# A change to a kernel

A Trainium2 kernel in raw Bass. Each change is traced through the code before it is run; then its result is given, and at the end why.

## The inputs

From the reference program:

~~~python
kernel_name = 'mk_decoder_preln_d1_seqx_r2_47ac77'
~~~

The reference program's inputs, by name, type and shape:

~~~text
x: float32 [16, 224, 512]
ctx_1024: float32 [16, 750, 512]
mask_1x1xSxS2_fk1: float32 [1, 1, 224, 750]
L0_attn_norm_w: float32 [512]
L0_attn_W_in: float32 [512, 2048]
L0_attn_conv_w: float32 [1024, 4]
L0_attn_conv_b: float32 [1024]
L0_attn_W_x: float32 [1024, 96]
L0_attn_W_dt: float32 [64, 1024]
L0_attn_b_dt: float32 [1024]
L0_attn_A_log: float32 [1024, 16]
L0_attn_D: float32 [1024]
L0_attn_W_out: float32 [1024, 512]
L0_xattn_Wq: float32 [512, 512]
L0_xattn_bq: float32 [512]
L0_xattn_Wk: float32 [512, 512]
L0_xattn_bk: float32 [512]
L0_xattn_Wv: float32 [512, 512]
L0_xattn_bv: float32 [512]
L0_xattn_Wo: float32 [512, 512]
L0_xattn_bo: float32 [512]
L0_ffn_w1: float32 [2048, 512]
L0_ffn_b1: float32 [2048]
L0_ffn_w2: float32 [512, 2048]
L0_ffn_b2: float32 [512]
~~~

## The kernel

This version passes the check below. Parts that the changes do not touch are left out, as marked.

~~~python
from contextlib import ExitStack
import numpy as np
import concourse.bass as bass
from concourse import mybir
P = 128
F32 = mybir.dt.float32
F32R = mybir.dt.float32r
ALU = mybir.AluOpType
ACT = mybir.ActivationFunctionType
AX_X = mybir.AxisListType.X
BANK = 512
EPS = 1e-5
NEG_INF_SCALE = -1e9
LOG1P_SMALL = 2.0 ** -8
class Memory:
    def __init__(self, nc, stack, prefix):
        self.nc, self.stack, self.prefix = nc, stack, prefix
    def sbuf(self, name, shape, dtype=F32):
        return self.stack.enter_context(self.nc.sbuf_tensor(self.prefix + name, shape, dtype))
    def arena(self, name, shape):
        self.sbuf(name, shape)
        return self.nc.sbuf_base - int(np.prod(shape[1:])) * 4
    def inside(self, name, shape, start, dtype=F32):
        return self.nc.alloc_sbuf_tensor_at(self.prefix + name, shape, dtype, offset=start)
    def psum(self, name, shape):
        return self.stack.enter_context(self.nc.psum_tensor(self.prefix + name, shape, F32))
# ... lines 27 to 33 left out
class Steps:
    def __init__(self, engine, sem):
        self.engine, self.sem, self.count = engine, sem, 0
    def after(self, instruction):
        instruction.then_inc(self.sem, 1)
        self.count += 1
    def settle(self):
        self.engine.wait_ge(self.sem, self.count)
class Shared:
    def __init__(self, mem, D, F):
        start = mem.arena("shared", [P, D // P, F])
        row = 4 * F
        self.w_in = [mem.inside(f"w_in{i}", [P, D // P, 2 * P], start + i * row // 2) for i in range(2)]
        self.kv_out = [mem.inside(f"kv_out{i}", [P, D], start + (4 + i) * row // 4) for i in range(2)]
        self.piece = mem.inside("piece", [P, D], start + 6 * row // 4)
        self.small = start + 7 * row // 4
        self.wv = mem.inside("wv", [P, D // P, D], start + 2 * row)
        self.ctx = [mem.inside(f"ctx{i}", [P, D // P, 250], start + (6 + i) * row // 2) for i in range(2)]
# ... lines 52 to 76 stand in the diff
    engine = steps.engine
    steps.after(engine.tensor_tensor(tmp, guess, guess, ALU.mult))
    steps.settle()
    steps.after(engine.tensor_tensor(tmp, tmp, value, ALU.mult))
    steps.settle()
    steps.after(engine.tensor_scalar(tmp, tmp, -0.5, 1.5, ALU.mult, ALU.add))
    steps.settle()
    return engine.tensor_tensor(out, tmp, guess, ALU.mult)
def mamba_phase(nc, t, x1_dram, bc_dram, du_dram, k_dram, v_dram, wsum, ident, shared, early):
    B, L, D = t["x"].shape
    TT = L // 2
    KD = D // P
    DI = t["W_out"].shape[0]
    M = DI // P
    R = t["W_dt"].shape[0]
    N = bc_dram.shape[1] // 2
# ... lines 93 to 95 left out
    TAPS = t["conv_w"].shape[1]
# ... lines 97 to 100 left out
    SLOTS = G4 * M
# ... lines 102 to 105 left out
    XS = 4
    AHEAD = 5
    WINS = len(shared.w_in)
    KC = 125
    CHUNKS = t["ctxT"].shape[2] // KC
    WIDE = 2 * KC
# ... lines 112 to 114 left out
    OUTS = len(shared.kv_out)
    LAST = M - 2
    SCALE = float(D // 16) ** -0.5
    assert TT <= P and 2 * L <= BANK and R + 2 * N <= P and CHUNK <= 2 * BANK and R == 64 and DG == 32
    assert (B - 1) % ZS == 0 and (B - 1) % XS == XS - 1
    pe, act, dve, pool, sp = nc.tensor, nc.scalar, nc.vector, nc.gpsimd, nc.sync
    with ExitStack() as stack:
        mem = Memory(nc, stack, "a_")
# ... lines 123 to 126 left out
        w_x, w_dt, h, hT, conv, du = (early[name] for name in ("w_x", "w_dt", "h", "scan_hT", "conv", "du"))
# ... lines 128 to 135 left out
        xt = [*(early[f"scan_xt{i}"] for i in range(XS - 1)), mem.sbuf("xt3", [TT, 2, D])]
        stats = mem.sbuf("stats", [TT, 2, 6])
        mv = mem.sbuf("mv", [TT, 2, 2])
        squares = mem.sbuf("squares", [TT, 2, 2])
        mean = mem.sbuf("mean", [TT, 2])
        guess = mem.sbuf("guess", [TT, 2, 2])
# ... lines 142 to 156 left out
        S = mem.semaphores(
            "weights", "w_out_in", "w_in0", "w_in1", "w_kv_in", "ctx0", "ctx1",
            "kv_ps", "kv", "kv_out0", "kv_out1",
            "xin0", "xin1", "xin2", "xin3", "xout0", "xout1", "xout2", "xout3", "piece", "bc_stored",
            "bc0", "bc1", "du_out", "rep0", "rep1", "rep2",
            "a_exp", "const", "log_small", "squares", "guess", "gain", "h", "res", "hT_ps", "hT", "x_ps", "z_ps",
# ... lines 163 to 170 left out
        ALL = B * SLOTS
        slots = range(-68, ALL + 50)
# ... lines 173 to 201 left out
        first = (16, 17, 18, 22, 24, 26, 28, 30, 31)
        usual = (1, 3, 5, 12, 14, 18, 20, 22, 24, 26, 30)
        last_but_one = (1, 3, 5, 12, 13, 14, 15, 16, 17, 18, 19, 20, 21, 22, 23, 24, 26, 28, 29, 30)
        last = (-1, 1, 2, 3, 5, 6, 7, 12, 13, 14, 15, 16, 17, 18, 19, 20, 21, 22, 23, 24)
# ... lines 206 to 209 left out
        for n, slot in enumerate(kv_slot):
# ... lines 211 to 214 left out
        bank_of = {}
# ... lines 216 to 230 left out
            def take_bank(unit, sem, value):
                bank = bank_of[unit] = turn[0] % BANKS
                turn[0] += 1
                if freed[bank] is not None:
                    pe.wait_ge(*freed[bank])
                freed[bank] = (S[sem], value)
                return bank
# ... lines 238 to 542 left out
            steps = Steps(dve, S["dve_step"])
# ... lines 544 to 613 left out
                dve.tensor_scalar(early["mask"][:], early["mask"][:], NEG_INF_SCALE, None, ALU.mult)
                dve.wait_ge(S["next_bq"], 16)
                dve.tensor_scalar(early["bq"][:], early["bq"][:], SCALE, None, ALU.mult)
# ... lines 617 to 620 left out
                    e = dve.tensor_scalar(early["ln"][:, i, :], early["xt0"][:, i, :], early["mv"][:, i, 0:1],
                                          early["rstd"][:, i:i + 1], ALU.subtract, ALU.mult)
# ... lines 623 to 640 left out
                    dve.tensor_scalar(a_neg[:], a_neg[:], -1.0, None, ALU.mult).then_inc(S["const"], 1)
# ... lines 642 to 656 left out
            steps = Steps(pool, S["pool_step"])
# ... lines 658 to 711 left out
                pool.tensor_scalar(early["var_eps"][:], early["mv"][:, :, 1], EPS, None, ALU.add).then_inc(S["next_var"], 1)
# ... lines 713 to 841 left out
        scalar_program()
        vector_program()
# ... lines 844 to 861 stand in the diff
    KD = D // P
    HEADS = 16
    DH = D // HEADS
    GROUP = P // DH
    GROUPS = HEADS // GROUP
    SLOTS = HEADS
    KC = 125
    CHUNKS = KEYS // KC
    HALF = KEYS // 2
    PAIRS = CHUNKS // 2
    SCALE = float(DH) ** -0.5
    N_ALL = B * SLOTS
    assert KC * CHUNKS == KEYS and CHUNKS % 2 == 0 and 2 * L <= BANK
    pe, act, dve, pool, sp = nc.tensor, nc.scalar, nc.vector, nc.gpsimd, nc.sync
    with ExitStack() as stack:
        mem = Memory(nc, stack, "b_")
        wq, wo, bq, mask, ln, hT = (early[name] for name in ("wq", "wo", "bq", "mask", "ln", "hT"))
        bv = mem.sbuf("bv", [P, KD])
        bv_wide = mem.sbuf("bv_wide", [P, KD, TT])
        bo = mem.sbuf("bo", [P, D])
        stats1, mv1, var_eps, guess, tmp, rstd = (early[n] for n in ("stats", "mv", "var_eps", "guess", "tmp", "rstd"))
# ... lines 883 to 885 left out
        xt = [early["xt0"], mem.sbuf("xt1", [TT, 2, D])]
        stats = mem.sbuf("stats", [TT, 2, 6])
        sc = [mem.sbuf(f"sc{i}", [TT, GROUP, KEYS]) for i in range(2)]
        half_min = mem.sbuf("half_min", [TT, 2, GROUP])
        nmax = mem.sbuf("nmax", [TT, 2, GROUP])
        esum = mem.sbuf("esum", [TT, 2, HEADS])
        rsum = mem.sbuf("rsum", [TT, 2, GROUP])
        rwide = mem.sbuf("rwide", [TT, 2, GROUP, DH])
# ... lines 894 to 909 stand in the diff
        def pairs_of(tile):
            return tile // PAIRS, tile % PAIRS
        def place(m, pair):
            first = m % 2 * 2 * CHUNKS + 4 * pair
# ... lines 914 to 916 left out
        def tensor_program():
            freed = [None, None]
            count = [0]
            def take_bank(unit, sem, value):
                bank = bank_of[unit] = count[0] % 2
                count[0] += 1
                if freed[bank] is not None:
                    pe.wait_ge(*freed[bank])
                freed[bank] = (S[sem], value)
                return bank
            def signal(unit, instruction):
                unit_of[unit] = unit_of.get("last", 0) + 1
                unit_of["last"] = unit_of[unit]
                instruction.then_inc(S["unit"], 1)
# ... lines 931 to 989 left out
            def weigh_v(b, g):
# ... lines 991 to 1001 left out
                mm.then_inc(S["pv"], 1)
            def out_proj(b, i):
                bank = take_bank(("o", b, i), "x2", 2 * b + i + 1)
                pe.wait_ge(S["oT"], GROUPS * (b + 1))
                for g in range(GROUPS):
# ... lines 1007 to 1016 stand in the diff
                    transpose_p(slot - 2, 0)
                for b in range(B):
# ... lines 1019 to 1025 left out
                for b in range(B):
# ... lines 1027 to 1030 left out
                    if 6 <= at < 6 + SLOTS and (at - 6) % 4 == 0:
                        spread_sums(b * GROUPS + (at - 6) // 4)
                    if at == SLOTS + 4:
                        out_proj(b, 0)
                    if at == SLOTS + 7:
# ... lines 1036 to 1041 stand in the diff
                act.wait_ge(S["unit"], unit_of["q", b * GROUPS - 1, 0])
                act.activation(hT[:, 2 * part:2 * part + 2, :],
                               ups[:, bank_of["hT", b, part], 0:2 * L].rearrange("p (k l) -> p k l", k=2),
                               ACT.Copy).then_inc(S["hT"], 1)
# ... lines 1046 to 1050 left out
            def keep_q(G):
# ... lines 1052 to 1055 left out
                act.activation(q32[G % 2][:], ups[:, bank_of["q", G, 0], 0:L], ACT.Identity, bias=bq[:, g:g + 1],
                               scale=SCALE).then_inc(S["q32"], 1)
# ... lines 1058 to 1067 left out
            def keep_pT(m, pair):
# ... lines 1069 to 1072 left out
                act.activation(place(m, pair), transposed(tile), ACT.Copy).then_inc(S["pt_act"], 1)
            def keep_sums(G):
                act.wait_ge(S["unit"], unit_of["r", G, 0])
                if G:
                    act.wait_ge(S["oT"], G)
# ... lines 1078 to 1088 stand in the diff
                if ready and slot % 2 == 0:
                    exponential(2 * slot - 2)
# ... lines 1091 to 1094 left out
                for b in range(B):
                    at = slot - b * SLOTS
                    if at == -5 and b:
                        guess_rsqrt(b)
                    if at == -4 and b:
                        keep_hT(b, 0)
# ... lines 1101 to 1112 stand in the diff
                for i in range(2):
                    steps.after(dve.bn_stats(stats1[:, i, :], xt[b % 2][:, i, :]))
                steps.settle()
                if b >= 2:
                    dve.wait_ge(S["ln"], b - 1)
# ... lines 1118 to 1121 left out
            def normalise(b):
# ... lines 1123 to 1126 left out
                for i in range(2):
                    e = dve.tensor_scalar(ln[:, i, :], xt[b % 2][:, i, :], mv1[:, i, 0:1], rstd[:, i:i + 1],
                                          ALU.subtract, ALU.mult)
                e.then_inc(S["ln"], 1)
            def widen_bv():
                dve.wait_ge(S["bv_in"], 16)
# ... lines 1133 to 1139 stand in the diff
                cols = slice(half * HALF, (half + 1) * HALF)
                dve.wait_ge(S["s_ps"], n + 1)
# ... lines 1142 to 1145 left out
                for j in range(GROUP):
                    dve.tensor_tensor_reduce(
                        out=sc[block % 2][:, j, cols], in0=sps[0:TT, j, 0:HALF], in1=mask[:, block % 2, cols],
                        scale=-1.0, scalar=3.0e38, op0=ALU.add, op1=ALU.min,
# ... lines 1150 to 1176 left out
                dve.tensor_tensor(oT[b % 2][:, g, :], ups[:, bank_of["pv", G, 0], 0:L], rb[:],
                                  ALU.mult).then_inc(S["oT"], 1)
# ... lines 1179 to 1183 left out
            def row_stats(b):
                dve.wait_ge(S["x2"], 2 * (b + 1))
                if b:
                    dve.wait_ge(S["stats"], b)
                for i in range(2):
                    e = dve.bn_stats(stats[:, i, :], xt[b % 2][:, i, :])
                e.then_inc(S["x2_read"], 1)
                dve.wait_ge(S["x2_read"], b + 1)
# ... lines 1192 to 1201 stand in the diff
                    at = slot - b * SLOTS
                    if 7 <= at < 7 + SLOTS and (at - 7) % 4 == 0:
# ... lines 1204 to 1218 left out
                for b in range(B):
                    at = slot - b * SLOTS
                    if at == SLOTS + 4:
# ... lines 1222 to 1227 stand in the diff
                pool.wait_ge(S["stats1"], b)
                if b >= 2:
                    pool.wait_ge(S["row_guess"], b - 1)
                pool.tensor_scalar(var_eps[:], mv1[:, :, 1], EPS, None, ALU.add).then_inc(S["row_var"], 1)
                pool.wait_ge(S["row_guess"], b)
                pool.wait_ge(S["row_var"], b)
# ... lines 1234 to 1239 stand in the diff
                else:
                    pool.wait_ge(S["bo"], 1)
                for i in range(2):
                    e = pool.tensor_tensor(xt[b % 2][:, i, :], xt[b % 2][:, i, :], bo[0:TT, :], ALU.add)
                e.then_inc(S["res"], 1)
            for slot in slots:
                for b in range(B):
                    at = slot - b * SLOTS
                    if at == -6 and b:
# ... lines 1249 to 1254 stand in the diff
                    sp.wait_ge(S[f"xout{b % 2}"], 16 * (b // 2))
                    sp.wait_ge(S["x2_read"], b - 1)
                sp.dma_start(xt[b % 2][:], x1_dram[b].rearrange("(i p) d -> p i d", p=TT)).then_inc(S[f"xin{b % 2}"], 16)
            def load_k(b):
                if b >= 2:
                    sp.wait_ge(S["s_ps"], SLOTS * (b - 1))
                sp.dma_start(keys[b % 2][:], k_dram[b]).then_inc(S[f"k{b % 2}"], 16)
            def store_x2(b):
# ... lines 1263 to 1269 stand in the diff
                if b >= 2:
                    sp.wait_ge(S["pv"], GROUPS * (b - 1))
# ... lines 1272 to 1280 stand in the diff
                        load_k(b)
                    if at == -8 and b:
                        load_x1(b)
                    if at == -4 and b:
                        load_v(b)
# ... lines 1286 to 1303 stand in the diff
    STEPS = B * L // T
    KD = D // P
# ... lines 1306 to 1364 stand in the diff
                    for part in range(2):
                        mm = pe.matmul(fps[:, n % 3, 0:T], s1[:, k, f * P:(f + 1) * P], hT[c % 2][part][:, k, :],
                                       start=(k == 0 and part == 0), stop=(k == KD - 1 and part == 1))
                mm.then_inc(S["f_ps"], 1)
# ... lines 1369 to 1395 stand in the diff
                engine.wait_ge(S["o_tile"], TILES * (c + 1))
# ... lines 1397 to 1454 stand in the diff
                if n > LAG:
                    after_second(dve, n - LAG - 1)
                dve.tensor_copy(gT[n % (LAG + 1)][0][:], g32[n % 2][:]).then_inc(S["g_hi"], 1)
            def scale_out(c):
                for i in range(TILES):
                    m = c * TILES + i
                    dve.wait_ge(S["o_tile"], m + 1)
                    if m >= 2:
                        dve.wait_ge(S["sum"], m - 1)
                    dve.tensor_tensor(prod[m % 2][:], ops[:, i, :], alpha2_row[:],
                                      ALU.mult).then_inc(S["prod"], 1)
            for slot in slots:
                if 0 <= slot < ALL:
# ... lines 1468 to 1483 stand in the diff
            def split_g(n):
                hi, lo = gT[n % (LAG + 1)]
                pool.wait_ge(S["g_hi"], n + 1)
                pool.tensor_tensor(lo[:], g32[n % 2][:], hi[:].bitcast(F32), ALU.subtract).then_inc(S["g_lo"], 1)
            def add_out(c):
                pool.wait_ge(S["res"], c + 1)
                for i in range(TILES):
                    m = c * TILES + i
                    pool.wait_ge(S["prod"], m + 1)
                    pool.tensor_tensor(xt[c % 3][:, i, :], xt[c % 3][:, i, :], prod[m % 2][:],
                                       ALU.add).then_inc(S["sum"], 1)
            for slot in slots:
                if 0 <= slot < ALL:
# ... lines 1497 to 1503 stand in the diff
        def sync_program():
            def load_x2(c):
# ... lines 1506 to 1514 stand in the diff
                    if at == -12:
                        load_x2(c)
                    if at == FT + LAG - 1:
# ... lines 1518 to 1534 stand in the diff
    B, L, D = t["x"].shape
    TT = L // 2
    N = (t["W_x"].shape[1] - t["W_dt"].shape[0]) // 2
    F = t["w1"].shape[0]
    x1_dram = nc.dram_tensor("x1_scratch", (B, L, D), F32).ap()
    x2_dram = nc.dram_tensor("x2_scratch", (B, L, D), F32).ap()
    mv_dram = nc.dram_tensor("mv_scratch", (B, L, 2), F32).ap()
    bc_dram = nc.dram_tensor("bc_scratch", (B, 2 * N, L), F32).ap()
    du_dram = nc.dram_tensor("du_scratch", (B, P, t["W_out"].shape[0] // P, 2, L), F32).ap()
    k_dram = nc.dram_tensor("k_scratch", (B, P, D // P, t["ctxT"].shape[2]), F32).ap()
    v_dram = nc.dram_tensor("v_scratch", (B, t["ctxT"].shape[2], D), F32).ap()
    with ExitStack() as stack:
        mem = Memory(nc, stack, "")
        ident = mem.sbuf("ident", [P, P])
# ... lines 1549 to 1558 stand in the diff
    def columns(a):
        return np.asarray(a).reshape(-1, P).T
# ... lines 1561 to 1570 left out
    arrays = {"x": i["x"], "ctxT": i["ctx_1024"].transpose(0, 2, 1), "mask": i["mask_1x1xSxS2_fk1"][0, 0],
              "ident": np.eye(P, dtype=np.float32), "fold": np.tile(np.eye(32, dtype=np.float32), (4, 1)), **mamba, **xattn, **ffn}
# ... lines 1573 to 1580 left out
~~~

## The check

Each version is built for the chip and then run in the instruction-level simulator with its race detector on. The run must end, and the outputs must be finite and agree with the reference within bounds. A version can fail by a data race, a semaphore race, a deadlock, NaN or inf, wrong values, a read of memory that it has not written, or a refusal by the build. The simulator fills memory that was never written with NaN and refuses most reads of bytes that still belong to an earlier tile. The race detector takes semaphore waits and drains, with what follows from them, as order. Queue order serves between TensorE's matmuls and transposes, except in the row-tile case below; on another engine it does not order a compute instruction's write after an earlier compute instruction's read, whatever the distance. It also counts as data races, when nothing orders them, two engines on one PSUM bank and 32-partition quadrant, reads included; two matmuls from different row tiles of one tiling mode into one bank and quadrant; and two Pool instructions in which different Q7 cores both read or both write the same 16 partitions, the cores being counted from each operand's start partition. A wait on an engine's compute instruction covers its earlier compute instructions. Most reads of SBUF or PSUM bytes last written under another tensor's name are refused, padding included.

## Change 1, to the kernel above

~~~diff
--- before.py
+++ after.py
@@ -52,25 +52,35 @@
         self.beside_ctx = start + 4 * row - 96
         self.raw_1, self.s1 = mem.inside("raw_w1", [P, D // P, F], start), mem.inside("s1", [P, D // P, F], start, F32R)
 class Early:
-    def __init__(self, mem, L, D, DI, R, N, KEYS, KC=125):
-        TT, KD, M = L // 2, D // P, DI // P
+    def __init__(self, mem, L, D, DI, R, N, KEYS, F, KC=125):
+        TT, KD, M, FT = L // 2, D // P, DI // P, F // P
         scan = (("w_x", [P, M, R + 2 * N]), ("w_dt", [R + 1, DI]), ("h", [TT, 2, D]), ("scan_hT", [P, KD, L]),
                 ("conv", [P, M, L]), ("du", [P, M, 2, L]), ("zs1", [P, M, L]), ("zs2", [P, M, L]),
                 *((f"scan_xt{i}", [TT, 2, D]) for i in range(3)))
-        attention = (("keys0", [P, KD, KEYS]), ("wq", [P, KD, D]), ("mask", [TT, 2, KEYS]), ("xt0", [TT, 2, D]),
-                     ("ln", [TT, 2, D]), ("hT", [P, KD, L]), ("bq", [P, KD]), ("mv", [TT, 2, 2]), ("var_eps", [TT, 2]),
-                     ("guess", [TT, 2]), ("tmp", [TT, 2]), ("rstd", [TT, 2]), ("stats", [TT, 2, 6]),
-                     ("v0", [KC, KEYS // KC, D]), ("wo", [P, KD, D]))
+        attention = (("keys0", [P, KD, KEYS]), ("v0", [KC, KEYS // KC, D]), ("wq", [P, KD, D]), ("xt0", [TT, 2, D]),
+                     ("ln", [TT, 2, D]), ("hT", [P, KD, L]), ("mask", [TT, 2, KEYS]), ("bq", [P, KD]), ("mv", [TT, 2, 2]),
+                     ("var_eps", [TT, 2]), ("guess", [TT, 2]), ("tmp", [TT, 2]), ("rstd", [TT, 2]), ("stats", [TT, 2, 6]),
+                     ("wo", [P, KD, D]), ("b1", [P, FT]), ("alpha1", [P, FT]), ("b2", [P, D]), ("alpha2_row", [P, D]))
         def words(shape):
             return -(-int(np.prod(shape[1:])) // 8) * 8
         sizes = [sum(words(shape) for _, shape in group) for group in (scan, attention)]
-        self.start = mem.arena("early", [P, max(sizes)])
-        self.tiles = {}
+        start = mem.arena("early", [P, max(sizes)])
+        self.tiles, place = {}, {}
         for group in (scan, attention):
-            at = self.start
+            at = start
             for name, shape in group:
-                self.tiles[name] = mem.inside("early_" + name, shape, at)
+                self.tiles[name], place[name] = mem.inside("early_" + name, shape, at), at
                 at += 4 * words(shape)
+        row = 4 * D
+        assert 4 * KEYS * KD >= 5 * row and KEYS // KC >= 6 and place["wo"] + KD * row >= place["hT"] + 8 * row
+        for name, shape, at, dtype in (
+            ("x_0", [P, 4, D], place["keys0"], F32), ("x_1", [P, 4, D], place["hT"], F32),
+            ("x_2", [P, 4, D], place["hT"] + 4 * row, F32), ("rows", [P, 4, D], place["v0"], F32),
+            ("rowsT_hi", [P, KD, 4 * P], place["wq"], F32R), ("rowsT_lo", [P, KD, 4 * P], place["xt0"], F32R),
+            *((f"{name}_w2_{i}", [P, D], at, dtype) for name, dtype in (("raw", F32), ("sign", F32R))
+              for i, at in enumerate((place["keys0"] + 4 * row, place["v0"] + 4 * row, place["v0"] + 5 * row))),
+        ):
+            self.tiles[name] = mem.inside("early_" + name, shape, at, dtype)
     def __getitem__(self, name):
         return self.tiles[name]
 def newton_rsqrt(steps, out, guess, value, tmp):
@@ -844,18 +854,7 @@
         gpsimd_program()
         sync_program()
         mem.end()
-def rstd_of_rows(act, steps, mem, S, mv, rstd):
-    dve = steps.engine
-    rows, tiles, _ = mv.shape
-    var_eps, guess, tmp = (mem.sbuf(n, [rows, tiles]) for n in ("row_var", "row_guess", "row_tmp"))
-    dve.tensor_scalar(var_eps[:], mv[:, :, 1], EPS, None, ALU.add).then_inc(S["row_var"], 1)
-    act.wait_ge(S["row_var"], 1)
-    act.activation(guess[:], var_eps[:], ACT.Ln).then_inc(S["row_log"], 1)
-    act.wait_ge(S["row_log"], 1)
-    act.activation(guess[:], guess[:], ACT.Exp, scale=-0.5).then_inc(S["row_guess"], 1)
-    dve.wait_ge(S["row_guess"], 1)
-    newton_rsqrt(steps, rstd[:], guess[:], var_eps[:], tmp[:]).then_inc(S["rstd"], 1)
-def attention_phase(nc, t, x1_dram, x2_dram, k_dram, v_dram, mv_dram, mv2, ident, shared, early):
+def attention_phase(nc, t, x1_dram, x2_dram, k_dram, v_dram, mv_dram, mv2, row_mv, wsum, ident, shared, early):
     B, D, KEYS = t["ctxT"].shape
     L = x1_dram.shape[1]
     TT = L // 2
@@ -894,16 +893,32 @@
         pT = [mem.sbuf(f"pT{i}", [KC, 2, GROUP * CHUNKS, TT]) for i in range(2)]
         rb = mem.sbuf("rb", [P, L])
         oT = [mem.sbuf(f"oT{i}", [P, GROUPS, L]) for i in range(2)]
+        x2_var, x2_guess, x2_tmp = (mem.sbuf(name, [TT, 2]) for name in ("x2_var", "x2_guess", "x2_tmp"))
+        alpha2 = mem.sbuf("alpha2", [P, KD])
+        diag = mem.sbuf("diag", [P, KD, P])
+        ones = mem.sbuf("ones", [P, P])
+        last_w2 = mem.arena("last_w2", [P, D])
+        raw_w2 = [*(early[f"raw_w2_{i}"] for i in range(3)), mem.inside("raw_w2_3", [P, D], last_w2)]
+        s2 = [*(early[f"sign_w2_{i}"] for i in range(3)), mem.inside("sign_w2_3", [P, D], last_w2, F32R)]
+        alpha1, alpha2_row, b1, b2 = (early[name] for name in ("alpha1", "alpha2_row", "b1", "b2"))
+        rows_in, rows, rowsT = early["x_0"], early["rows"], (early["rowsT_hi"], early["rowsT_lo"])
+        F = t["w1"].shape[0]
+        FT = F // P
+        T = 4 * P
+        LAST = (B - 1) * SLOTS
+        ROWS_AT = (LAST + 13, LAST + 15, LAST + 16, LAST + 17)
         sps = mem.psum("sps", [P, 4, BANK])
         tps = mem.psum("tps", [P, 2, BANK])
         ups = mem.psum("ups", [P, 2, BANK])
         S = mem.semaphores(
-            "bv_in", "rows", "w1_in", "k0", "k1",
+            "bv_in", "bo_in", "w1_in", "k0", "k1",
             "xin0", "xin1", "xout0", "xout1", "stats1", "row_var", "row_log", "row_guess", "rstd",
             "ln", "res", "unit", "hT", "q32", "v0", "v1", "bv", "bo",
             "s_ps", "ttr", "nmax", "exp", "t_ps", "pt_act", "pt_dve",
-            "rwide", "rb", "pv", "oT", "x2", "x2_read", "stats", "stats_out", "dve_step", "pool_step")
-        slots = range(-6, B * SLOTS + SLOTS // 2 + 1)
+            "rwide", "rb", "pv", "oT", "x2", "x2_read", "stats", "stats_out", "dve_step", "pool_step",
+            "x2_var", "x2_log", "x2_guess", "x2_rstd", "biases", "const", "alpha2", "alpha2_row", "s1", "mv_in0", "mv_in1",
+            "rows_in", "w2_in", "w2", "rows", "rows_hi", "rows_lo", "f_ps")
+        slots = range(-6, B * SLOTS + SLOTS // 2 + 2)
         unit_of, bank_of = {}, {}
         def loads(b):
             return b // 2 + b % 2
@@ -1007,10 +1022,33 @@
                     mm = pe.matmul(ups[0:TT, bank, :], oT[b % 2][:, g, i * TT:(i + 1) * TT], wo[:, g, :],
                                    start=(g == 0), stop=(g == GROUPS - 1))
                 signal(("o", b, i), mm)
+            def spread_alpha():
+                bank = take_bank("alpha", "alpha2_row", 1)
+                pe.wait_ge(S["const"], KD + 1)
+                for k in range(KD):
+                    mm = pe.matmul(ups[:, bank, k * P:(k + 1) * P], ones[:], diag[:, k, :], start=True, stop=True)
+                signal("alpha", mm)
+            def transpose_rows(k):
+                bank = take_bank(("rows", k), "rows_lo", k + 1)
+                pe.wait_ge(S["rows"], 1)
+                for i in range(4):
+                    mm = pe.transpose(ups[:, bank, i * P:(i + 1) * P], rows[:, i, k * P:(k + 1) * P], ident[:])
+                signal(("rows", k), mm)
+            def hidden(f):
+                pe.wait_ge(S["s1"], KD)
+                pe.wait_ge(S["rows_lo"], KD)
+                pe.wait_ge(S["ttr"], GROUP * N_ALL)
+                for k in range(KD):
+                    for part in range(2):
+                        mm = pe.matmul(sps[:, f, 0:T], shared.s1[:, k, f * P:(f + 1) * P], rowsT[part][:, k, :],
+                                       start=(k == 0 and part == 0), stop=(k == KD - 1 and part == 1))
+                mm.then_inc(S["f_ps"], 1)
             for slot in slots:
                 before = 2 <= slot <= N_ALL + 1
                 if slot == 3:
                     value_bias()
+                if slot == 8:
+                    spread_alpha()
                 if 0 <= slot < N_ALL:
                     scores(slot)
                 if before:
@@ -1036,6 +1074,11 @@
                         out_proj(b, 1)
                 if before:
                     transpose_p(slot - 2, 2)
+                if slot in ROWS_AT:
+                    transpose_rows(ROWS_AT.index(slot))
+            for f in range(3):
+                hidden(f)
+            pe.wait_ge(S["f_ps"], 3)
         def scalar_program():
             def keep_hT(b, part):
                 act.wait_ge(S["unit"], unit_of["hT", b, part])
@@ -1078,11 +1121,25 @@
                 act.activation(rb[:], ups[:, bank_of["r", G, 0], 0:L], ACT.Copy).then_inc(S["rb"], 1)
             def sign_w1(k):
                 act.wait_ge(S["w1_in"], 16)
-                act.activation(shared.s1[:, k, :], shared.raw_1[:, k, :], ACT.Sign)
+                act.activation(shared.s1[:, k, :], shared.raw_1[:, k, :], ACT.Sign).then_inc(S["s1"], 1)
+            def sign_w2(i):
+                act.wait_ge(S["w2_in"], 16 * 4)
+                act.activation(s2[i][:], raw_w2[i][:], ACT.Sign).then_inc(S["w2"], 1)
+            def guess_rsqrt_x2(b):
+                act.wait_ge(S["x2_var"], b + 1)
+                act.activation(x2_guess[:], x2_var[:], ACT.Ln).then_inc(S["x2_log"], 1)
+                act.wait_ge(S["x2_log"], b + 1)
+                act.activation(x2_guess[:], x2_guess[:], ACT.Exp, scale=-0.5).then_inc(S["x2_guess"], 1)
+            def keep_rows(k):
+                act.wait_ge(S["unit"], unit_of["rows", k])
+                act.wait_ge(S["unit"], unit_of["q", B * GROUPS - 1, 0])
+                act.activation(rowsT[0][:, k, :], ups[:, bank_of["rows", k], :], ACT.Copy).then_inc(S["rows_hi"], 1)
             for slot in slots:
                 before = 2 <= slot <= N_ALL + 1
                 if slot - 3 * SLOTS in range(KD):
                     sign_w1(slot - 3 * SLOTS)
+                if slot - LAST - 10 in range(4):
+                    sign_w2(slot - LAST - 10)
                 ready = 1 <= slot <= N_ALL
                 if before:
                     keep_pT(slot - 2, 0)
@@ -1101,12 +1158,17 @@
                         keep_hT(b, 1)
                     if 6 <= at < 6 + SLOTS and (at - 6) % 4 == 0:
                         keep_sums(b * GROUPS + (at - 6) // 4)
+                    if at == SLOTS + 9:
+                        guess_rsqrt_x2(b)
                 if ready:
                     exponential(2 * slot - 1 - slot % 2)
                 if before:
                     keep_pT(slot - 2, 2)
                 if ready and slot % 2:
                     exponential(2 * slot - 1)
+                if slot in ROWS_AT:
+                    keep_rows(ROWS_AT.index(slot))
+            act.preload_act_table_set("gelu_and_others")
         def vector_program(steps):
             def stats_of_x1(b):
                 dve.wait_ge(S[f"xin{b % 2}"], 16 * loads(b))
@@ -1133,7 +1195,7 @@
                 dve.tensor_copy(bv_wide[:], bv[:].unsqueeze(2).broadcast_to([P, KD, TT])).then_inc(S["bv"], 1)
             def fold_bv():
                 dve.wait_ge(S["unit"], unit_of["bv"])
-                dve.wait_ge(S["rows"], 16)
+                dve.wait_ge(S["bo_in"], 16)
                 dve.tensor_tensor(bo[0:TT, :], bo[0:TT, :], ups[0:TT, bank_of["bv"], :], ALU.add).then_inc(S["bo"], 1)
             def negate_and_mask(n):
                 block, half = n // 2, n % 2
@@ -1192,10 +1254,40 @@
                 for i in range(2):
                     e = dve.bn_aggr(mv2[:, 2 * b + i, :], stats[:, i, :])
                 e.then_inc(S["stats"], 1)
+            def scales():
+                dve.tensor_scalar(alpha1[:], wsum[:, 0:FT], 1.0 / D, None, ALU.mult)
+                dve.tensor_reduce(alpha2[:], wsum[:, FT:].rearrange("p (r c) -> p r c", c=F // D), AX_X,
+                                  ALU.add).then_inc(S["alpha2"], 1)
+                dve.wait_ge(S["alpha2"], 1)
+                for k in range(KD):
+                    dve.tensor_scalar(diag[:, k, :], ident[:], alpha2[:, k:k + 1], 1.0 / F, ALU.mult,
+                                      ALU.mult).then_inc(S["const"], 1)
+                dve.memset(ones[:], 1.0).then_inc(S["const"], 1)
+            def keep_alpha():
+                dve.wait_ge(S["unit"], unit_of["alpha"])
+                dve.tensor_copy(alpha2_row[:], ups[:, bank_of["alpha"], 0:D]).then_inc(S["alpha2_row"], 1)
+            def normalise_rows():
+                dve.wait_ge(S["rows_in"], 16)
+                dve.wait_ge(S["mv_in0"], 16)
+                dve.wait_ge(S["pv"], GROUPS * (B - 1))
+                for i in range(4):
+                    e = dve.tensor_scalar(rows[:, i, :], rows_in[:, i, :], row_mv[:, i, 0:1], row_mv[:, i, 1:2],
+                                          ALU.subtract, ALU.mult)
+                e.then_inc(S["rows"], 1)
+            def split_rows(k):
+                dve.wait_ge(S["rows_hi"], k + 1)
+                dve.wait_ge(S["unit"], unit_of["hT", B - 1, 1])
+                dve.wait_ge(S["xout0"], 16 * (B // 2))
+                dve.tensor_tensor(rowsT[1][:, k, :], ups[:, bank_of["rows", k], :], rowsT[0][:, k, :].bitcast(F32),
+                                  ALU.subtract).then_inc(S["rows_lo"], 1)
             for slot in slots:
                 before = 2 <= slot <= N_ALL + 1
                 if slot == 2:
                     widen_bv()
+                if slot == 6:
+                    scales()
+                if slot == 9:
+                    keep_alpha()
                 if slot == 5:
                     fold_bv()
                 for b in range(B):
@@ -1222,6 +1314,10 @@
                         add_residual(b, 0)
                     if at == SLOTS + 7:
                         add_residual(b, 1)
+                if slot == LAST + 11:
+                    normalise_rows()
+                if slot in ROWS_AT:
+                    split_rows(ROWS_AT.index(slot))
         def gpsimd_program():
             steps = Steps(pool, S["pool_step"])
             def rsqrt_of_rows(b):
@@ -1234,6 +1330,14 @@
                 if b >= 2:
                     pool.wait_ge(S["ln"], b - 1)
                 newton_rsqrt(steps, rstd[:], guess[:], var_eps[:], tmp[:]).then_inc(S["rstd"], 1)
+            def rsqrt_of_x2(b):
+                pool.wait_ge(S["stats"], b + 1)
+                if b:
+                    pool.wait_ge(S["x2_guess"], b)
+                pool.tensor_scalar(x2_var[:], mv2[:, 2 * b:2 * b + 2, 1], EPS, None, ALU.add).then_inc(S["x2_var"], 1)
+                pool.wait_ge(S["x2_guess"], b + 1)
+                pool.wait_ge(S["x2_var"], b + 1)
+                newton_rsqrt(steps, mv2[:, 2 * b:2 * b + 2, 1], x2_guess[:], x2_var[:], x2_tmp[:]).then_inc(S["x2_rstd"], 1)
             def add_bo(b):
                 if b:
                     pool.wait_ge(S["ln"], b)
@@ -1249,6 +1353,8 @@
                         rsqrt_of_rows(b)
                     if at == -6:
                         add_bo(b)
+                    if at == SLOTS + 8:
+                        rsqrt_of_x2(b)
         def sync_program():
             def load_x1(b):
                 if b >= 2:
@@ -1263,7 +1369,7 @@
                 sp.wait_ge(S["x2"], 2 * (b + 1))
                 sp.dma_start(x2_dram[b].rearrange("(i p) d -> p i d", p=TT), xt[b % 2][:]).then_inc(S[f"xout{b % 2}"], 16)
             def store_stats(b):
-                sp.wait_ge(S["stats"], b + 1)
+                sp.wait_ge(S["x2_rstd"], b + 1)
                 sp.dma_start(mv_dram[b].rearrange("(i p) c -> p i c", p=TT),
                              mv2[:, 2 * b:2 * b + 2, :]).then_inc(S["stats_out"], 16)
             def load_v(b):
@@ -1272,9 +1378,30 @@
                 sp.dma_start(v[b % 2][:], v_dram[b].rearrange("(c p) d -> p c d", p=KC)).then_inc(S[f"v{b % 2}"], 16)
             def load_w1():
                 sp.dma_start(shared.raw_1[:], t["w1T"].rearrange("(k p) f -> p k f", p=P)).then_inc(S["w1_in"], 16)
+            def load_mv(first, last, sem):
+                sp.wait_ge(S["stats_out"], 16 * -(-last * P // L))
+                sp.dma_start(row_mv[:, first:last, :],
+                             mv_dram.rearrange("b l c -> (b l) c").rearrange("(n p) c -> p n c", p=P)[:, first:last, :]
+                             ).then_inc(S[sem], 16)
+            def load_rows():
+                sp.wait_ge(S["s_ps"], SLOTS * (B - 1))
+                sp.dma_start(rows_in[:], x2_dram.rearrange("b l d -> (b l) d").rearrange("(n p) d -> p n d", p=P)[:, 0:4, :]
+                             ).then_inc(S["rows_in"], 16)
+            def load_w2():
+                sp.wait_ge(S["pv"], GROUPS * (B - 1))
+                for i in range(4):
+                    sp.dma_start(raw_w2[i][:], t["w2T"][i * P:(i + 1) * P, :]).then_inc(S["w2_in"], 16)
+            ready = (B - 1) * L // P
             for slot in slots:
                 if slot == 2 * SLOTS:
                     load_w1()
+                if slot == LAST - SLOTS:
+                    load_mv(0, 4, "mv_in0")
+                if slot == LAST + 4:
+                    load_rows()
+                    load_w2()
+                if slot == LAST + 9:
+                    load_mv(4, ready, "mv_in1")
                 for b in range(B):
                     at = slot - b * SLOTS
                     if at == -6 and b:
@@ -1286,18 +1413,23 @@
                     if at == SLOTS + 8:
                         store_x2(b)
                         store_stats(b)
+            sp.wait_ge(S["mv_in1"], 16)
             sp.wait_ge(S["stats_out"], 16 * B)
             for b in range(B - 2, B):
                 sp.wait_ge(S[f"xout{b % 2}"], 16 * (b // 2 + 1))
+            sp.wait_ge(S["biases"], 16 * 2)
         act.dma_start(bv[:], t["bv"]).then_inc(S["bv_in"], 16)
-        act.dma_start(bo[:], t["bo"].partition_broadcast(P)).then_inc(S["rows"], 16)
+        act.dma_start(bo[:], t["bo"].partition_broadcast(P)).then_inc(S["bo_in"], 16)
+        for dst, src in ((b1[:], t["b1"]), (b2[:], t["b2"].partition_broadcast(P))):
+            act.dma_start(dst, src).then_inc(S["biases"], 16)
         tensor_program()
         scalar_program()
         vector_program(Steps(dve, S["dve_step"]))
         gpsimd_program()
         sync_program()
         mem.end()
-def ffn_phase(nc, t, x2_dram, mv_dram, out, wsum, ident, shared, early):
+        return last_w2
+def ffn_phase(nc, t, x2_dram, mv_dram, out, row_mv, ident, shared, early, last_w2):
     B, L, D = x2_dram.shape
     TILES = 4
     T = TILES * P
@@ -1306,59 +1438,48 @@
     F = t["w1"].shape[0]
     FT = F // P
     LAG = 2
-    assert T <= BANK and D <= BANK and B * L % T == 0 and wsum.shape[1] == FT + F // D * KD
+    assert T <= BANK and D <= BANK and B * L % T == 0
     pe, act, dve, pool, sp = nc.tensor, nc.scalar, nc.vector, nc.gpsimd, nc.sync
     with ExitStack() as stack:
         mem = Memory(nc, stack, "c_")
         s1 = shared.s1
-        w2, s2 = mem.inside("raw_w2", [P, FT, D], early.start), mem.inside("s2", [P, FT, D], early.start, F32R)
-        b1 = mem.sbuf("b1", [P, FT])
-        b2 = mem.sbuf("b2", [P, D])
-        ones = mem.sbuf("ones", [P, P])
-        alpha1 = mem.sbuf("alpha1", [P, FT])
-        alpha2 = mem.sbuf("alpha2", [P, KD])
-        diag = mem.sbuf("diag", [P, KD, P])
-        alpha2_row = mem.sbuf("alpha2_row", [P, D])
-        mv = mem.sbuf("mv", [P, B * L // P, 2])
-        rstd = mem.sbuf("rstd", [P, B * L // P])
-        xt = [mem.sbuf(f"xt{i}", [P, TILES, D]) for i in range(3)]
-        ln = mem.sbuf("ln", [P, TILES, D])
-        hT = [[mem.sbuf(f"hT{i}_{n}", [P, KD, T], F32R) for n in ("hi", "lo")] for i in range(2)]
+        QUARTER = F // D
+        b1, b2, alpha1, alpha2_row = (early[name] for name in ("b1", "b2", "alpha1", "alpha2_row"))
+        places = [mem.arena(f"w2_{a}", [P, QUARTER, D]) for a in range(1, KD)]
+        w2 = [mem.inside(f"raw_w2_{a}", [P, QUARTER, D], place) for a, place in enumerate(places, 1)]
+        signs = [mem.inside(f"sign_w2_{a}", [P, QUARTER, D], place, F32R) for a, place in enumerate(places, 1)]
+        s2 = [*(early[f"sign_w2_{i}"][:] for i in range(3)), mem.inside("last_w2", [P, D], last_w2, F32R)[:],
+              *(tile[:, i, :] for tile in signs for i in range(QUARTER))]
+        xt = [early[f"x_{i}"] for i in range(3)]
+        ln = early["rows"]
+        hT = [[early["rowsT_hi"], early["rowsT_lo"]], [mem.sbuf(f"hT1_{n}", [P, KD, T], F32R) for n in ("hi", "lo")]]
         g32 = [mem.sbuf(f"g32_{i}", [P, T]) for i in range(2)]
         gT = [[mem.sbuf(f"gT{i}_{n}", [P, T], F32R) for n in ("hi", "lo")] for i in range(LAG + 1)]
         prod = [mem.sbuf(f"prod{i}", [P, D]) for i in range(2)]
+        fps = mem.psum("fps", [P, 3, BANK])
         tps = mem.psum("tps", [P, BANK])
-        fps = mem.psum("fps", [P, 3, BANK])
         ops = mem.psum("ops", [P, TILES, BANK])
         S = mem.semaphores(
-            "weights", *(f"w2_{a}" for a in range(KD)), "xin0", "xin1", "xin2", "xout0", "xout1", "xout2",
-            "mv_in", "row_var", "row_log", "row_guess", "rstd", "alpha1", "const", "alpha2_ps", "alpha2", "sign",
-            "ln", "res", "h_ps", "h_hi", "h_lo", "f_ps", "gelu", "g_hi", "g_lo", "o_ps", "o_tile", "prod", "sum",
-            "dve_step")
+            *(f"w2_{a}" for a in range(1, KD)), "xin0", "xin1", "xin2", "xout0", "xout1", "xout2", "mv_in", "sign", "ln", "res", "h_ps", "h_hi", "h_lo", "f_ps", "gelu", "g_hi", "g_lo", "o_ps", "o_tile", "prod", "sum")
         w2T = t["w2T"].rearrange("(a c p) d -> a p c d", p=P, c=F // D)
-        quarter = [slice(a * (F // D), (a + 1) * (F // D)) for a in range(KD)]
         x2_tiles = x2_dram.rearrange("b l d -> (b l) d").rearrange("(n p) d -> p n d", p=P)
         out_tiles = out.rearrange("b l d -> (b l) d").rearrange("(n p) d -> p n d", p=P)
-        slots = range(-12, STEPS * FT + LAG + 1)
+        slots = range(STEPS * FT + LAG + 1)
         ALL = STEPS * FT
+        MADE = 3
+        ready = (B - 1) * L // P
         def tensor_program():
-            pe.wait_ge(S["weights"], 16 * 2)
-            pe.wait_ge(S["const"], KD + 2)
-            for k in range(KD):
-                mm = pe.matmul(tps[:, k * P:(k + 1) * P], ones[:], diag[:, k, :], start=True, stop=True)
-            mm.then_inc(S["alpha2_ps"], 1)
-            pe.wait_ge(S["alpha2"], 1)
             def transpose_h(c, k):
-                pe.wait_ge(S["ln"], c + 1)
-                if c * KD + k:
-                    pe.wait_ge(S["h_lo"], c * KD + k)
+                pe.wait_ge(S["ln"], c)
+                if (c - 1) * KD + k:
+                    pe.wait_ge(S["h_lo"], (c - 1) * KD + k)
                 for i in range(TILES):
                     mm = pe.transpose(tps[:, i * P:(i + 1) * P], ln[:, i, k * P:(k + 1) * P], ident[:])
                 mm.then_inc(S["h_ps"], 1)
             def hidden(n):
                 c, f = n // FT, n % FT
                 if f == 0:
-                    pe.wait_ge(S["h_lo"], (c + 1) * KD)
+                    pe.wait_ge(S["h_lo"], c * KD)
                 if n >= 3:
                     pe.wait_ge(S["gelu"], n - 2)
                 for k in range(KD):
@@ -1369,27 +1490,29 @@
             def second(n):
                 c, f = n // FT, n % FT
                 pe.wait_ge(S["g_lo"], n + 1)
-                if c == 0 and f % (F // D) == 0:
-                    pe.wait_ge(S["sign"], f // (F // D) + 1)
+                if c == 0 and f and f % QUARTER == 0:
+                    pe.wait_ge(S["sign"], f // QUARTER)
                 for i in range(TILES):
                     if f == 0 and c:
                         pe.wait_ge(S["prod"], TILES * (c - 1) + i + 1)
                     for part in range(2):
-                        mm = pe.matmul(ops[:, i, :], gT[n % (LAG + 1)][part][:, i * P:(i + 1) * P], s2[:, f, :],
+                        mm = pe.matmul(ops[:, i, :], gT[n % (LAG + 1)][part][:, i * P:(i + 1) * P], s2[f],
                                        start=(f == 0 and part == 0), stop=(f == FT - 1 and part == 1))
                     if f == FT - 1:
                         mm.then_inc(S["o_tile"], 1)
                 if f < FT - 1:
                     mm.then_inc(S["o_ps"], 1)
             for slot in slots:
-                if 0 <= slot < ALL:
+                if MADE <= slot < ALL:
                     hidden(slot)
                 if LAG <= slot < ALL + LAG:
                     second(slot - LAG)
-                for c in range(STEPS):
+                for c in range(1, STEPS):
                     at = slot - c * FT
                     if -6 <= at < -6 + KD:
                         transpose_h(c, at + 6)
+        def loads(c):
+            return c // 3 + (c % 3 > 0)
         def after_second(engine, n):
             c, f = n // FT, n % FT
             if f == FT - 1:
@@ -1397,58 +1520,46 @@
             else:
                 engine.wait_ge(S["o_ps"], c * (FT - 1) + f + 1)
         def scalar_program():
-            act.wait_ge(S["weights"], 16 * 2)
-            act.wait_ge(S["alpha1"], 1)
             def sign_w2(a):
                 act.wait_ge(S[f"w2_{a}"], 16)
-                act.activation(s2[:, quarter[a], :], w2[:, quarter[a], :], ACT.Sign).then_inc(S["sign"], 1)
+                act.activation(signs[a - 1][:], w2[a - 1][:], ACT.Sign).then_inc(S["sign"], 1)
             def keep_h(c, k):
-                act.wait_ge(S["h_ps"], c * KD + k + 1)
+                act.wait_ge(S["h_ps"], (c - 1) * KD + k + 1)
                 if c >= 2:
-                    act.wait_ge(S["f_ps"], (c - 1) * FT)
+                    act.wait_ge(S["f_ps"], (c - 1) * FT - MADE)
                 act.activation(hT[c % 2][0][:, k, :], tps[:, 0:T], ACT.Copy).then_inc(S["h_hi"], 1)
             def gelu(n):
                 f = n % FT
-                act.wait_ge(S["f_ps"], n + 1)
+                if n >= MADE:
+                    act.wait_ge(S["f_ps"], n + 1 - MADE)
                 if n >= 2:
                     act.wait_ge(S["g_lo"], n - 1)
                 act.activation(g32[n % 2][:], fps[:, n % 3, 0:T], ACT.Gelu, scale=alpha1[:, f:f + 1],
                                bias=b1[:, f:f + 1]).then_inc(S["gelu"], 1)
             for slot in slots:
-                if slot + 1 in range(0, FT, F // D):
-                    sign_w2((slot + 1) // (F // D))
+                if slot + 1 in range(QUARTER, FT, QUARTER):
+                    sign_w2((slot + 1) // QUARTER)
                 if 0 <= slot < ALL:
                     gelu(slot)
-                for c in range(STEPS):
+                for c in range(1, STEPS):
                     at = slot - c * FT
                     if -6 <= at < -6 + KD:
                         keep_h(c, at + 6)
-        def vector_program(steps):
-            dve.wait_ge(S["weights"], 16 * 2)
-            dve.tensor_scalar(alpha1[:], wsum[:, 0:FT], 1.0 / D, None, ALU.mult).then_inc(S["alpha1"], 1)
-            dve.tensor_reduce(alpha2[:], wsum[:, FT:].rearrange("p (r c) -> p r c", c=F // D), AX_X,
-                              ALU.add).then_inc(S["const"], 1)
-            dve.wait_ge(S["const"], 1)
-            for k in range(KD):
-                dve.tensor_scalar(diag[:, k, :], ident[:], alpha2[:, k:k + 1], 1.0 / F, ALU.mult,
-                                  ALU.mult).then_inc(S["const"], 1)
-            dve.memset(ones[:], 1.0).then_inc(S["const"], 1)
-            dve.wait_ge(S["alpha2_ps"], 1)
-            dve.tensor_copy(alpha2_row[:], tps[:, 0:D]).then_inc(S["alpha2"], 1)
-            dve.wait_ge(S["alpha2"], 1)
-            dve.wait_ge(S["rstd"], 1)
+        def vector_program():
             def normalise(c):
-                dve.wait_ge(S[f"xin{c % 3}"], 16 * (c // 3 + 1))
-                if c:
-                    dve.wait_ge(S["h_ps"], c * KD)
+                dve.wait_ge(S[f"xin{c % 3}"], 16 * loads(c))
+                if c >= 2:
+                    dve.wait_ge(S["h_ps"], (c - 1) * KD)
+                if c == STEPS - 1:
+                    dve.wait_ge(S["mv_in"], 16)
                 for i in range(TILES):
                     n = TILES * c + i
-                    e = dve.tensor_scalar(ln[:, i, :], xt[c % 3][:, i, :], mv[:, n, 0:1], rstd[:, n:n + 1],
+                    e = dve.tensor_scalar(ln[:, i, :], xt[c % 3][:, i, :], row_mv[:, n, 0:1], row_mv[:, n, 1:2],
                                           ALU.subtract, ALU.mult)
                 e.then_inc(S["ln"], 1)
             def split_h(c, k):
                 hi, lo = hT[c % 2]
-                dve.wait_ge(S["h_hi"], c * KD + k + 1)
+                dve.wait_ge(S["h_hi"], (c - 1) * KD + k + 1)
                 dve.tensor_tensor(lo[:, k, :], tps[:, 0:T], hi[:, k, :].bitcast(F32), ALU.subtract).then_inc(S["h_lo"], 1)
             def split_g(n):
                 dve.wait_ge(S["gelu"], n + 1)
@@ -1468,16 +1579,16 @@
                     split_g(slot)
                 for c in range(STEPS):
                     at = slot - c * FT
-                    if at == -8:
+                    if at == -8 and c:
                         normalise(c)
-                    if -6 <= at < -6 + KD:
+                    if -6 <= at < -6 + KD and c:
                         split_h(c, at + 6)
                     if at == FT + LAG - 1:
                         scale_out(c)
         def gpsimd_program():
-            pool.wait_ge(S["weights"], 16 * 2)
             def add_b2(c):
-                pool.wait_ge(S["ln"], c + 1)
+                if c:
+                    pool.wait_ge(S["ln"], c)
                 for i in range(TILES):
                     e = pool.tensor_tensor(xt[c % 3][:, i, :], xt[c % 3][:, i, :], b2[:], ALU.add)
                 e.then_inc(S["res"], 1)
@@ -1497,7 +1608,7 @@
                     split_g(slot)
                 for c in range(STEPS):
                     at = slot - c * FT
-                    if at == -8:
+                    if at == -8 or slot == c == 0:
                         add_b2(c)
                     if at == FT + LAG - 1:
                         add_out(c)
@@ -1506,9 +1617,15 @@
                 if c >= 3:
                     sp.wait_ge(S[f"xout{c % 3}"], 16 * (c // 3))
                 sp.dma_start(xt[c % 3][:], x2_tiles[:, TILES * c:TILES * (c + 1), :]).then_inc(S[f"xin{c % 3}"], 16)
+            def load_mv():
+                sp.dma_start(row_mv[:, ready:, :], mv_dram.rearrange("b l c -> (b l) c").rearrange("(n p) c -> p n c", p=P)
+                             [:, ready:, :]).then_inc(S["mv_in"], 16)
             def store_out(c):
                 sp.wait_ge(S["sum"], TILES * (c + 1))
                 sp.dma_start(out_tiles[:, TILES * c:TILES * (c + 1), :], xt[c % 3][:]).then_inc(S[f"xout{c % 3}"], 16)
+            for a in range(1, KD):
+                sp.dma_start(w2[a - 1][:], w2T[a]).then_inc(S[f"w2_{a}"], 16)
+            load_mv()
             for slot in slots:
                 for c in range(STEPS):
                     at = slot - c * FT
@@ -1518,17 +1635,9 @@
                         store_out(c)
             for c in range(STEPS - 3, STEPS):
                 sp.wait_ge(S[f"xout{c % 3}"], 16 * (c // 3 + 1))
-        act.dma_start(mv[:], mv_dram.rearrange("b l c -> (b l) c").rearrange("(n p) c -> p n c", p=P)).then_inc(S["mv_in"], 16)
-        for dst, src in ((b1[:], t["b1"]), (b2[:], t["b2"].partition_broadcast(P))):
-            act.dma_start(dst, src).then_inc(S["weights"], 16)
-        for a in range(KD):
-            act.dma_start(w2[:, quarter[a], :], w2T[a]).then_inc(S[f"w2_{a}"], 16)
-        dve_steps = Steps(dve, S["dve_step"])
-        dve.wait_ge(S["mv_in"], 16)
-        rstd_of_rows(act, dve_steps, mem, S, mv, rstd)
         tensor_program()
         scalar_program()
-        vector_program(dve_steps)
+        vector_program()
         gpsimd_program()
         sync_program()
 def decoder_layer(nc, t, out):
@@ -1549,10 +1658,11 @@
         mv2 = mem.sbuf("mv2", [TT, 2 * B, 2])
         wsum = mem.sbuf("wsum", [P, F // P + F // D * (D // P)])
         shared = Shared(mem, D, F)
-        early = Early(mem, L, D, t["W_out"].shape[0], t["W_dt"].shape[0], N, t["ctxT"].shape[2])
+        row_mv = mem.sbuf("row_mv", [P, B * L // P, 2])
+        early = Early(mem, L, D, t["W_out"].shape[0], t["W_dt"].shape[0], N, t["ctxT"].shape[2], F)
         mamba_phase(nc, t, x1_dram, bc_dram, du_dram, k_dram, v_dram, wsum, ident, shared, early)
-        attention_phase(nc, t, x1_dram, x2_dram, k_dram, v_dram, mv_dram, mv2, ident, shared, early)
-        ffn_phase(nc, t, x2_dram, mv_dram, out, wsum, ident, shared, early)
+        last_w2 = attention_phase(nc, t, x1_dram, x2_dram, k_dram, v_dram, mv_dram, mv2, row_mv, wsum, ident, shared, early)
+        ffn_phase(nc, t, x2_dram, mv_dram, out, row_mv, ident, shared, early, last_w2)
 def kernel(**inputs):
     import concourse.bacc as bacc
     from concourse.bass_utils import run_bass_kernel_spmd
~~~

### Trace

1. The diff in order.
- `Early`: attention tiles reordered (`v0` second, `mask` after `hT`). Adds `b1`, `alpha1`, `b2`, `alpha2_row`, and overlays `x_0..2`, `rows`, `rowsT_hi/lo`, `raw_w2_i`, `sign_w2_i`.
- `rstd_of_rows` removed.
- Attention tiles: `x2_var/guess/tmp`, `alpha2`, `diag`, `ones`, arena `last_w2`, more semaphores, one more slot.
- TensorE: `spread_alpha` (slot 8), `transpose_rows`, `hidden(0..2)` into `sps`.
- ScalarE: `sign_w2`, `guess_rsqrt_x2`, `keep_rows`, table preload.
- VectorE: `scales`, `keep_alpha`, `normalise_rows`, `split_rows`. Pool: `rsqrt_of_x2`.
- SP: `store_stats` waits `x2_rstd`; `load_mv` waits on `stats_out`; `load_rows`, `load_w2`; final waits.
- FFN: chunk 0's normalise and transposes and the first three hidden blocks dropped, `fps` first in PSUM, counts shifted, `c_last_w2` at the arena address, `load_mv` for the tail.

2. Sizes. `DG == 32`, 16 heads and the bank tests fit D = 512, KD = 4, GROUPS = 4. F = 2048 and L = 224 are working values, giving FT = 16, QUARTER = 4. `(B - 1) % XS == XS - 1` makes B a multiple of 4. B = 16 is used for numbers, with 8 and 4 beside it.

3. `Early` overlays. `keys0` is 12,000 bytes; `x_0` takes 8192 and `raw_w2_0` ends at 10,240. `v0` is 12,288; `rows` takes 8192 and two w2 rows reach 12,288. `rowsT_hi` fills `wq`; `rowsT_lo` covers `xt0` and `ln`. The last batch is odd, so it uses `keys1` and `v1`. `load_rows` waits `s_ps >= SLOTS * (B - 1)`, after the last read of `keys0`. `load_w2` and `normalise_rows` wait `pv >= GROUPS * (B - 1)`, after the last read of `v0`. `keep_rows` waits for the last `q` unit, the last reader of `wq`. These close. The waits under which the first phase loads reordered tiles are in left-out lines.

4. `rowsT_lo` over `xt0` and `ln`. `split_rows` waits `unit_of["hT", B - 1, 1]`, past the last transpose of `ln`, and `xout0 >= 16 * (B // 2)`. Even batches number B/2, so that is the full count of `xout0` and it follows the last store of `xt0`. VectorE's own earlier read in `row_stats` is covered by `dve.wait_ge(S["x2_read"], b + 1)`. Closed.

5. Alpha. `scales` increments `alpha2` and waits for it before `diag`. The four `diag` writes and `ones` make `const` = 5 = `KD + 1`, which `spread_alpha` waits for. `keep_alpha` waits for the unit and increments `alpha2_row`, which frees the bank. The operands are SBUF for TensorE and PSUM to SBUF for VectorE, both legal. Closed on the printed lines.

6. rstd of x2. Pool reads `mv2` after `stats >= b + 1`, ScalarE makes the guess, Pool's `newton_rsqrt` ends in `x2_rstd`, and SP stores after `x2_rstd >= b + 1`. `x2_var` is rewritten for the next batch after `x2_guess >= b`. Its earlier Pool read, in Newton's second operation, is waited by `steps.settle()`. Closed.

7. x2 rows in DRAM. `load_rows` reads batches 0 and 1 and the start of batch 2. Is their store complete? `load_x1(2)` waits `xout0 >= 16`, `load_x1(3)` waits `xout1 >= 16` and `load_x1(4)` waits `xout0 >= 32` on SP earlier. Each wait precedes the next store on that semaphore, so each names every DMA issued on it by then. Closed.

8. Statistics in DRAM: which increments satisfy the wait?
`sp.wait_ge(S["stats_out"], 16 * -(-last * P // L))` with `last` = 4 gives 16·3 = 48, meant as stores 0, 1 and 2.
`store_stats(b)` is issued at slot 16b + 24: 24, 40, 56, and so on. `load_mv(0, 4, "mv_in0")` sits at `LAST - SLOTS`.
With B = 16 that is slot 224. Stores 0 to 12 (slot 216) are already issued, and all increment `stats_out`. With B = 8 it is slot 96, with stores 0 to 4 issued. With B = 4 it is slot 32, where only store 0 is issued; there SP would wait before its own store 1 and stop for ever.
Does anything complete store 1 before store 2 is issued? `store_stats` waits only for `x2_rstd`. The `xout` waits concern other DMAs, and x2's store is issued before the statistics' store. No line between them waits on `stats_out`. The Trainium skill's DMA page says same-queue DMAs are not FIFO in completion, and that two in flight on one semaphore can fill each other's count. Stores 0 and 2 can therefore make 32 while store 1 has not landed, and store 3 the other 16. The wait names fewer increments than are out, and the DMA behind it reads `mv_dram` of batch 1.

9. Is the second such wait alike? `ready` = 26 for B = 16, giving 16·15 = 240. It is issued at LAST + 9 = 249, and store 14 is issued at 248. Fifteen stores are out, so 240 is their full total and is sound. The final wait of 16·B is also a full total, and so is the old code's only wait on `stats_out`. `w2_in >= 64` is the sum of its four loads. Only the first `load_mv` wait is partial.

10. TensorE `hidden(0..2)` into `sps`. `ttr >= GROUP * N_ALL` covers every VectorE read of the scores, `s1 >= KD` the signs, and `rows_lo >= KD` the rows. `start` falls on the first of eight matmuls per bank. Values and banks are sound.

11. FFN reads what attention wrote. `gelu(0)` takes `fps[:, 0, 0:T]` and skips the `f_ps` wait for n < 3. The bytes were written as `b_sps`, but the reader is `c_fps`. Likewise `s2[3]` is `mem.inside("last_w2", ...)` in FFN, while the sign was written under `b_sign_w2_3`. The check refuses most reads of bytes last written under another name. No FFN write reaches either before its read, so this is a second fault, met in the last phase.

12. FFN counts. `hidden(3)` is the first FFN block and increments `f_ps` to 1; `gelu(3)` waits 3 + 1 - 3 = 1. `keep_h(2)` waits 16 - 3 = 13, the end of chunk 1's predecessor. `transpose_h(1, 0)` has index 0 and waits only `ln >= 1`, made by `normalise(1)` at slot 8. `loads(3)` = 1 matches a first load of `x_0` in this phase, and `loads(1)` = 1. `sign` 1 to 3 serves f = 4, 8, 12. Closed.

13. Weighing. The partial wait on `stats_out` comes in the attention phase, before FFN starts. It is unsound whatever the timing, since no printed line orders the stores' completions. The renamed PSUM and w2 reads come later and would give G if the detector let the first by. A batch count of 4 would turn the same wait into a deadlock. The other new hand-offs close on their lines. The forecast is a semaphore race on `stats_out` at the first `load_mv`.

Verdict before the run: it fails with a semaphore race (chance of passing: 17 in 100).

### Result

The version read memory that it had not written, or went out of bounds.

~~~text
RuntimeError: Attempt to read data for psum tensor c_fps (id: 7) accessed memory that's potentially conflicting with
  - b_sps (line 26, 
~~~

## Trying a fix

Step 11 found it: the reader `c_fps` (id 7) meets PSUM bytes written as `b_sps`; the message is cut after "line 26,". One shared handle is needed. The w2 row repeats the slip, and step 8's partial `stats_out` wait is ordered too.

~~~diff
--- before.py
+++ after.py
@@ -855,5 +855,5 @@
         sync_program()
         mem.end()
-def attention_phase(nc, t, x1_dram, x2_dram, k_dram, v_dram, mv_dram, mv2, row_mv, wsum, ident, shared, early):
+def attention_phase(nc, t, x1_dram, x2_dram, k_dram, v_dram, mv_dram, mv2, row_mv, wsum, ident, shared, early, sps):
     B, D, KEYS = t["ctxT"].shape
     L = x1_dram.shape[1]
@@ -908,5 +908,4 @@
         LAST = (B - 1) * SLOTS
         ROWS_AT = (LAST + 13, LAST + 15, LAST + 16, LAST + 17)
-        sps = mem.psum("sps", [P, 4, BANK])
         tps = mem.psum("tps", [P, 2, BANK])
         ups = mem.psum("ups", [P, 2, BANK])
@@ -1371,4 +1370,6 @@
             def store_stats(b):
                 sp.wait_ge(S["x2_rstd"], b + 1)
+                if b:
+                    sp.wait_ge(S["stats_out"], 16 * b)
                 sp.dma_start(mv_dram[b].rearrange("(i p) c -> p i c", p=TT),
                              mv2[:, 2 * b:2 * b + 2, :]).then_inc(S["stats_out"], 16)
@@ -1429,6 +1430,6 @@
         sync_program()
         mem.end()
-        return last_w2
-def ffn_phase(nc, t, x2_dram, mv_dram, out, row_mv, ident, shared, early, last_w2):
+        return s2[3]
+def ffn_phase(nc, t, x2_dram, mv_dram, out, row_mv, ident, shared, early, last_w2, sps):
     B, L, D = x2_dram.shape
     TILES = 4
@@ -1449,5 +1450,5 @@
         w2 = [mem.inside(f"raw_w2_{a}", [P, QUARTER, D], place) for a, place in enumerate(places, 1)]
         signs = [mem.inside(f"sign_w2_{a}", [P, QUARTER, D], place, F32R) for a, place in enumerate(places, 1)]
-        s2 = [*(early[f"sign_w2_{i}"][:] for i in range(3)), mem.inside("last_w2", [P, D], last_w2, F32R)[:],
+        s2 = [*(early[f"sign_w2_{i}"][:] for i in range(3)), last_w2[:],
               *(tile[:, i, :] for tile in signs for i in range(QUARTER))]
         xt = [early[f"x_{i}"] for i in range(3)]
@@ -1457,6 +1458,6 @@
         gT = [[mem.sbuf(f"gT{i}_{n}", [P, T], F32R) for n in ("hi", "lo")] for i in range(LAG + 1)]
         prod = [mem.sbuf(f"prod{i}", [P, D]) for i in range(2)]
-        fps = mem.psum("fps", [P, 3, BANK])
-        tps = mem.psum("tps", [P, BANK])
+        fps = sps
+        tps = fps[:, 3, :]
         ops = mem.psum("ops", [P, TILES, BANK])
         S = mem.semaphores(
@@ -1662,6 +1663,7 @@
         early = Early(mem, L, D, t["W_out"].shape[0], t["W_dt"].shape[0], N, t["ctxT"].shape[2], F)
         mamba_phase(nc, t, x1_dram, bc_dram, du_dram, k_dram, v_dram, wsum, ident, shared, early)
-        last_w2 = attention_phase(nc, t, x1_dram, x2_dram, k_dram, v_dram, mv_dram, mv2, row_mv, wsum, ident, shared, early)
-        ffn_phase(nc, t, x2_dram, mv_dram, out, row_mv, ident, shared, early, last_w2)
+        sps = mem.psum("sps", [P, 4, BANK])
+        last_w2 = attention_phase(nc, t, x1_dram, x2_dram, k_dram, v_dram, mv_dram, mv2, row_mv, wsum, ident, shared, early, sps)
+        ffn_phase(nc, t, x2_dram, mv_dram, out, row_mv, ident, shared, early, last_w2, sps)
 def kernel(**inputs):
     import concourse.bacc as bacc
~~~

Both phases now name the hidden blocks and the fourth w2 row by the handles that wrote them. PSUM stays at eight banks: four shared, then two and two, or four for `ops`. Each statistics store waits for the earlier ones, so uncounted increments follow the counted ones. The risks are indexing `tps` as a view, the w2 handle outliving its arena, and a later FFN fault that the first stop hid; a pass is likelier than not. Chance of passing: 77 in 100.

The patched version passed the check.

The pass confirms the shared `sps` handle and the returned `s2[3]`; the hunks were not run on a chip. They close both name mismatches, but there they likely only quiet the check: the same instructions use the same PSUM banks and the same w2 bytes under the names that wrote them. The added `stats_out` wait is more order than the data likely needs, and it holds SP at each `store_stats(b)` until the previous one has completed. The bytes of `s2[3]` stay unreserved in FFN once attention's arena closes; that arena could be allocated in `decoder_layer` after `mamba_phase`.

## Why change 1 failed

The deciding rule is the check's: most reads of bytes last written under another tensor's name are refused. Before the change FFN computed its first three hidden blocks and signed all of `w2` itself, so each reader used its own phase's tensors.

On a chip the failing version was likely harmless. PSUM has no names, both tensors are the first PSUM allocation of their phase, and `pe.wait_ge(S["f_ps"], 3)` stands before the phase ends. The message shows an overlap but not equal start addresses, and no chip run exists.

The trace in hindsight. Step 11 found the real fault, and step 13 ranked it behind step 8. Step 11's pair in `w2` breaks the same rule but was not reached; the patched version removes it too.

Step 8's "Stores 0 and 2 can therefore make 32 while store 1 has not landed" and step 13's "no printed line orders the stores' completions" likely do not hold where the first `load_mv` reads. With step 2's L = 224, `load_x1(5)` waits `xout1 >= 32`, which includes `store_x2(3)`, queued on SP after `store_stats(2)`. The Trainium skill's DMA page says that a semaphore increment lands after every earlier write of its SDMA engine, across queues. These stores have TT as slowest dimension, so likely the same engines; stores 1 and 2 have then landed before the first `load_mv` for B = 8 and 16. Step 8 set the `xout` waits aside as concerning other DMAs. That settles the data, and likely the count too, since the increments of the counted stores are earlier writes of the same engines; the first run got past this wait with no semaphore race on `stats_out`. The first run held the old form and got past this wait without a report before it stopped in FFN; the patched version adds an explicit one. Step 8's deadlock at B = 4 is ruled out as the tested size, since the first run already got past that wait.

To carry over. When a change hands on-chip results to a later phase, check that the reader uses the tensor that was written, since this check refuses most reads of bytes last written under another name, even at an equal address. Before calling a partial wait on a shared DMA semaphore a race, look also for waits on later DMAs of the same engines.
